# A change to a kernel

A Trainium2 kernel in Tile for eight cores. Each change is traced through the code before it is run; then its result is given, and at the end why.

## The inputs

From the reference program:

~~~python
kernel_name = 'mk_recurrent_d1_jaxref_r4_8a3611'
~~~

The reference program's inputs, by name, type and shape, before any split over the cores:

~~~text
L0_attn_x: bfloat16 [1, 4096, 256]
L0_attn_time_decay: bfloat16 [256]
L0_attn_time_first: bfloat16 [256]
L0_attn_time_mix_k: bfloat16 [1, 1, 256]
L0_attn_time_mix_v: bfloat16 [1, 1, 256]
L0_attn_time_mix_r: bfloat16 [1, 1, 256]
L0_attn_Wk: bfloat16 [256, 256]
L0_attn_Wv: bfloat16 [256, 256]
L0_attn_Wr: bfloat16 [256, 256]
L0_attn_Wo: bfloat16 [256, 256]
L0_ffn_cn_w1: bfloat16 [256, 256]
L0_ffn_cn_b1: bfloat16 [256]
L0_ffn_cn_w2: bfloat16 [256, 128]
L0_ffn_cn_b2: bfloat16 [128]
L0_ffn_cn_w3: bfloat16 [128, 64]
L0_ffn_cn_b3: bfloat16 [64]
L0_ffn_cn_w4: bfloat16 [64, 1]
L0_ffn_cn_b4: bfloat16 [1]
L0_ffn_gc_w1: bfloat16 [256, 128]
L0_ffn_gc_b1: bfloat16 [128]
L0_ffn_gc_w2: bfloat16 [128, 64]
L0_ffn_gc_b2: bfloat16 [64]
L0_ffn_gc_w3: bfloat16 [64, 1]
L0_ffn_gc_b3: bfloat16 [1]
L0_ffn_adaptive_range: bfloat16 [1]
~~~

## The kernel

This version passes the check below.

~~~python
import numpy as np
import ml_dtypes
from concourse import mybir
import concourse.bass as bass
from concourse.masks import make_identity
from concourse.libnrt import PhysicalAddress, get_dma_mask_from_physical, logical_to_physical_core_id
A = mybir.AluOpType
F = mybir.ActivationFunctionType
AX = mybir.AxisListType.X
f32 = mybir.dt.float32
bf = mybir.dt.bfloat16
LNEXP_SET = "natural_log_exp_and_others"
GELU_SET = "gelu_and_others"
EXP_SET = "exp_and_others"
def input_shard_spec():
    return {"L0_attn_x": (None, ("core_a", "core_b", "hbm"), None)}
def _rank_table():
    t = np.zeros((8, 128, 32), np.float32)
    for r in range(8):
        e = np.zeros((8, 2), np.float32)
        if r:
            e[r - 1] = 1.0
        t[r, :, 0:16] = e.reshape(-1)
        for j in range(8):
            t[r, :, 16 + j] = 512.0 * (r - 1 - j) if j < r else 0.0
            t[r, :, 24 + j] = 0.0 if j < r else 1e38
    return t
def _ramp_rows():
    n = 511 - np.arange(512)
    r = np.zeros((4, 512), np.float32)
    r[0::2] = 256 * (n // 256)
    r[1::2] = n % 256
    return r
def kernel(tc, ins, outs):
    nc = tc.nc
    with nc.allow_low_precision(reason="bf16 intermediates of a bf16 kernel"), tc.manual_schedule():
        _body(tc, nc, ins, outs[0])
def _body(tc, nc, ins, out):
    V, S, T, G, Y = nc.vector, nc.scalar, nc.tensor, nc.gpsimd, nc.sync
    I = {k.replace("L0_attn_", "").replace("L0_ffn_", ""): v[(slice(None),) * len(v.shape)] for k, v in ins.items()}
    RG = [list(range(8))]
    with tc.sbuf_pool(name="s", bufs=1) as P, \
            tc.psum_pool(name="pk", bufs=2) as PK, \
            tc.psum_pool(name="pr", bufs=1) as PR, \
            tc.psum_pool(name="ph", bufs=1) as PH, \
            tc.psum_pool(name="pm", bufs=3) as PM:
        def sb(name, shape, dt=bf):
            return P.tile(shape, dt, name=name)
        def mm(name, shape, dt=f32):
            return PM.tile(shape, dt, name=name, tag="mm")
        dump = PR.tile([128, 128], f32, name="dump", tag="tiny")
        def tiny(name, shape):
            return PR.tile(shape, f32, name=name, tag="tiny")
        def warm(n):
            for _ in range(n):
                T.matmul(dump[:, 0:128], lhsT=ident[:], rhs=ident[:], start=True, stop=True)
        xt = sb("xt", [128, 4, 256])
        xv = I["x"][0].rearrange("(n p) c -> p n c", p=128)
        Y.dma_start(out=xt[:, 2:4], in_=xv[:, 2:4])
        Y.dma_start(out=xt[:, 0:2], in_=xv[:, 0:2])
        W = {}
        def loadw(n):
            W[n] = sb("w_" + n, [128, 2, 256])
            Y.dma_start(out=W[n][:], in_=I[n].rearrange("(c p) d -> p c d", p=128))
        stA = sb("stA", [10, 128])
        stB = sb("stB", [7, 128])
        V.memset(stB[:], 0.0)
        def loadrow(q, t_, row, n):
            a = I[n]
            a = a[0, 0] if len(a.shape) == 3 else a
            q.dma_start(out=t_[row:row + 2, :], in_=a.rearrange("(c p) -> c p", p=128))
        loadrow(Y, stA, 4, "time_mix_k")
        loadw("Wk")
        loadrow(Y, stA, 6, "time_mix_v")
        loadrow(Y, stA, 8, "time_mix_r")
        loadw("Wv")
        loadw("Wr")
        loadw("cn_w1")
        gw1 = sb("gw1", [128, 2, 128])
        Y.dma_start(out=gw1[:], in_=I["gc_w1"].rearrange("(c p) d -> p c d", p=128))
        w2 = sb("w2", [128, 2, 128])
        Y.dma_start(out=w2[:], in_=I["cn_w2"].rearrange("(c p) d -> p c d", p=128))
        w3 = sb("w3", [128, 2, 128])
        V.memset(w3[:], 0.0)
        for h in range(2):
            Y.dma_start(out=w3[:, h, h * 64:h * 64 + 64], in_=I["cn_w3"])
        gw2 = sb("gw2", [128, 64])
        Y.dma_start(out=gw2[:], in_=I["gc_w2"])
        b1r = sb("b1r", [128, 128])
        V.memset(b1r[:], 0.0)
        Y.dma_start(out=b1r[0:2, :], in_=I["cn_b1"].rearrange("(c p) -> c p", p=128))
        brow = sb("brow", [1, 4])
        for n, w, row in (("cn_b2", 128, 0), ("gc_b1", 128, 1), ("cn_b3", 64, 2), ("gc_b2", 64, 3)):
            Y.dma_start(out=stB[row:row + 1, 0:w], in_=I[n].unsqueeze(0))
        Y.dma_start(out=stB[2:3, 64:128], in_=I["cn_b3"].unsqueeze(0))
        for n, row, o in (("cn_w4", 4, 0), ("gc_w3", 5, 0), ("cn_w4", 6, 64)):
            Y.dma_start(out=stB[row:row + 1, o:o + 64], in_=I[n].rearrange("p o -> o p"))
        for i, n in enumerate(("cn_b4", "gc_b3", "adaptive_range")):
            Y.dma_start(out=brow[:, i:i + 1], in_=I[n].unsqueeze(0))
        loadw("Wo")
        S.preload_act_table_set(LNEXP_SET)
        tenth = sb("tenth", [128, 1], f32)
        V.memset(tenth[:], 0.1)
        eps = sb("eps", [128, 1], f32)
        V.memset(eps[:], 1e-5)
        ones = sb("ones", [128, 256])
        V.memset(ones[:], 1.0)
        sgn = sb("sgn", [128, 2], f32)
        V.memset(sgn[0:64, 0:1], -1.0)
        V.memset(sgn[64:128, 0:1], 1.0)
        V.memset(sgn[0:64, 1:2], 1.0)
        V.memset(sgn[64:128, 1:2], -1.0)
        ident = sb("ident", [128, 128])
        make_identity(nc, ident[:])
        warm(30)
        loadrow(G, stA, 0, "time_decay")
        loadrow(G, stA, 2, "time_first")
        pid = G.partition_id()
        tab = sb("tab", [128, 32], f32)
        tdram = nc.inline_tensor(_rank_table(), "rank_table")
        G.dma_start(out=tab[:], in_=tdram[bass.ds(pid, 1)].rearrange("o p k -> (o p) k"))
        rrow = sb("rrow", [128, 512])
        V.memset(rrow[:], 0.0)
        w4r = sb("w4r", [128, 2, 128])
        V.memset(w4r[:], 0.0)
        rdram = nc.inline_tensor(_ramp_rows().astype(ml_dtypes.bfloat16), "ramp_rows")
        G.dma_start(out=rrow[0:4, :], in_=rdram[:, :])
        st = sb("st", [128, 4, 6], f32)
        mv = sb("mv", [128, 4, 2], f32)
        lnv = sb("lnv", [128, 4], f32)
        rstd = sb("rstd", [128, 4], f32)
        xn = sb("xn", [128, 4, 256])
        xT = sb("xT", [128, 2, 514])
        zero = sb("zero", [128, 1], f32)
        V.memset(zero[:], 0.0)
        def stats(h):
            for i in (2 * h, 2 * h + 1):
                V.bn_stats(st[:, i], xt[:, i])
            for i in (2 * h, 2 * h + 1):
                V.bn_aggr(mv[:, i], st[:, i])
            hs = slice(2 * h, 2 * h + 2)
            S.activation(lnv[:, hs], mv[:, hs, 1], F.Ln, bias=eps[:])
            S.activation(rstd[:, hs], lnv[:, hs], F.Exp, scale=-0.5)
        def norm_tile(i):
            V.tensor_scalar(xn[:, i], xt[:, i], mv[:, i, 0:1], rstd[:, i:i + 1], A.subtract, A.mult)
            tp = mm(f"tp{i}", [128, 2, 128], bf)
            for c in range(2):
                T.transpose(tp[:, c], xn[:, i, c * 128:(c + 1) * 128], ident[:])
            return tp
        def evac(i, tp):
            V.tensor_copy(xT[:, :, 2 + i * 128:130 + i * 128], tp[:])
        WA, WB = {}, {}
        col = sb("col", [128, 10], f32)
        om = sb("om", [128, 6], f32)
        def wtrans(n, c, pool=None):
            tp = mm(f"t{n}{c}", [128, 256], bf) if pool is None else PH.tile([128, 256], bf, name=f"t{n}{c}", tag=pool)
            for d in range(2):
                T.transpose(tp[:, d * 128:(d + 1) * 128], W[n][:, d, c * 128:(c + 1) * 128], ident[:])
            return tp
        def wevac(q, n, c, tp):
            if c == 0:
                WA[n] = sb("A" + n, [128, 2, 256])
                WB[n] = sb("B" + n, [128, 2, 256])
            S.activation(WA[n][:, c], tp[:], F.Copy, scale=col[:, 4 + 2 * q + c:5 + 2 * q + c])
            S.activation(WB[n][:, c], tp[:], F.Copy, scale=om[:, 2 * q + c:2 * q + c + 1])
        mine1 = sb("mine1", [128, 2], f32)
        stats(1)
        V.bn_stats(st[:, 0], xt[:, 0])
        V.bn_stats(st[:, 1], xt[:, 1])
        colp = mm("colp", [128, 10])
        T.matmul(colp[:], lhsT=stA[:], rhs=ident[0:10, 0:10], start=True, stop=True)
        S.activation(col[:], colp[:], F.Copy)
        S.activation(om[:], colp[:, 4:10], F.Copy, scale=-1.0, bias=1.0)
        t3 = norm_tile(3)
        t2 = norm_tile(2)
        V.bn_aggr(mv[:, 0], st[:, 0])
        V.bn_aggr(mv[:, 1], st[:, 1])
        S.activation(lnv[:, 0:2], mv[:, 0:2, 1], F.Ln, bias=eps[:])
        S.activation(rstd[:, 0:2], lnv[:, 0:2], F.Exp, scale=-0.5)
        V.tensor_copy(mine1[:], t3[:, :, 127])
        ev1 = sb("ev1", [128, 8, 2], f32)
        with tc.collective(replica_groups=RG, shared_outs=[ev1[:]], sems=1) as cc:
            inc = cc.remote_dma_broadcast_einops(ev1[:], mine1[:], remote_sem=cc.sems[0], repeat="R p f -> S p R f")
            cc.wait_inc(cc.sems[0], inc, acquire=[ev1[:]])
        wk0 = wtrans("Wk", 0, "h10")
        wk1 = wtrans("Wk", 1, "h11")
        evac(3, t3)
        ew0 = sb("ew0", [128, 2], f32)
        S.activation(ew0[:], col[:, 0:2], F.Exp)
        wevac(0, "Wk", 0, wk0)
        t1 = norm_tile(1)
        evac(2, t2)
        t0 = norm_tile(0)
        evac(1, t1)
        wevac(0, "Wk", 1, wk1)
        evac(0, t0)
        wn0 = sb("wn0", [128, 2], f32)
        G.tensor_scalar(wn0[:], ew0[:], -1.0, None, A.mult)
        w4c = sb("w4c", [128, 2, 4])
        wb = wn0[:].unsqueeze(2).to_broadcast([128, 2, 2])
        G.tensor_copy(w4c[:, :, 0:2], wb)
        G.tensor_tensor(w4c[:, :, 2:4], wb, w4c[:, :, 0:2], A.subtract)
        w4p = mm("w4p", [4, 2, 128], bf)
        wn = sb("wn", [128, 2], f32)
        G.tensor_tensor(wn[:], w4c[:, :, 0], w4c[:, :, 2], A.add)
        smp = tiny("smp", [128, 2])
        for c in range(2):
            for i in range(4):
                T.matmul(smp[:, c:c + 1], lhsT=xn[:, i, c * 128:(c + 1) * 128], rhs=ones[:, 0:1], start=(i == 0), stop=(i == 3))
        wv0 = wtrans("Wv", 0, "h10")
        for c in range(2):
            T.transpose(w4p[:, c], w4c[:, c], ident[:])
        S.activation(w4r[0:4], w4p[:], F.Copy)
        wevac(1, "Wv", 0, wv0)
        wv1 = wtrans("Wv", 1, "h11")
        wevac(1, "Wv", 1, wv1)
        for c in range(2):
            wevac(2, "Wr", c, wtrans("Wr", c))
        ind = sb("ind", [128, 512])
        G.memset(ind[:], 0.0)
        G.memset(ind[0:2, :], 1.0)
        G.affine_select(out=ind[0:2, :], in_=ind[0:2, :], compare_op=A.is_ge, fill=0.0, base=0, pattern=[[1, 512]], channel_multiplier=-256)
        G.affine_select(out=ind[0:2, :], in_=ind[0:2, :], compare_op=A.is_ge, fill=0.0, base=255, pattern=[[-1, 512]], channel_multiplier=256)
        k = [PK.tile([128, 512], f32, name=f"k{c}", tag="k") for c in range(2)]
        def proj(dst, n, c, ramp=False):
            cs_ = slice(c * 128, (c + 1) * 128)
            for i in range(2):
                T.matmul(dst, lhsT=WA[n][:, i, cs_], rhs=xT[:, i, 2:514], start=(i == 0), stop=False, skip_group_check=True)
            for i in range(2):
                T.matmul(dst, lhsT=WB[n][:, i, cs_], rhs=xT[:, i, 1:513], start=False, stop=(i == 1 and not ramp), skip_group_check=True)
            if ramp:
                T.matmul(dst, lhsT=w4r[:, c], rhs=rrow[:], start=False, stop=True, skip_group_check=True)
        pr1 = sb("pr1", [128, 8, 2], f32)
        V.tensor_tensor(pr1[:], ev1[:], tab[:, 0:16].rearrange("p (j f) -> p j f", j=8), A.mult)
        V.tensor_reduce(xT[:, :, 1], pr1[:].rearrange("p j f -> p f j"), AX, A.add)
        proj(k[0][:], "Wk", 0, ramp=True)
        proj(k[1][:], "Wk", 1, ramp=True)
        w1 = W["cn_w1"]
        w1t = sb("w1t", [128, 2, 256])
        V.tensor_scalar(w1t[:, 0], w1[:, 1], sgn[:, 0:1], None, A.mult)
        V.tensor_scalar(w1t[:, 1], w1[:, 0], sgn[:, 1:2], None, A.mult)
        X1 = sb("X1", [128, 4, 256])
        X2 = sb("X2", [128, 4, 256])
        def xpair(dst, wm, h):
            xp = mm(f"xp{h}", [128, 2, 256])
            for j in range(2):
                i = 2 * h + j
                for c in range(2):
                    T.matmul(xp[:, j], lhsT=xT[:, c, 2 + i * 128:130 + i * 128], rhs=wm[:, c], start=(c == 0), stop=(c == 1))
            return xp
        M = sb("M", [128, 2, 513], f32)
        mine2 = sb("mine2", [128, 8], f32)
        mx1 = sb("mx1", [128, 1], f32)
        we = sb("we", [128, 2, 512])
        v = sb("v", [128, 2, 512])
        junk = sb("junk", [128, 512])
        V.memset(M[:, :, 0], -1e38)
        ew = sb("ew", [128, 2], f32)
        V.tensor_scalar(ew[:], wn[:], -1.0, None, A.mult)
        sgb = sb("sgb", [128, 2], f32)
        V.tensor_tensor(sgb[:], wn[:], col[:, 2:4], A.add)
        V.tensor_scalar(sgb[:], sgb[:], -0.5, None, A.mult)
        WD = sb("WD", [128, 2, 8], f32)
        for c in range(2):
            V.scalar_tensor_tensor(WD[:, c], tab[:, 16:24], ew[:, c:c + 1], tab[:, 24:32], A.mult, A.add)
        V.tensor_copy(mine2[:, 6:8], smp[:])
        def mscan(c):
            V.tensor_tensor_scan(M[:, c, 1:513], zero[:].to_broadcast([128, 512]), k[c][:], -1e38, A.add, A.max)
        mscan(0)
        V.tensor_scalar(mine2[:, 0:1], M[:, 0, 512:513], -1.0, None, A.mult)
        V.tensor_reduce(mx1[:], k[1][:], AX, A.max)
        V.tensor_scalar(mine2[:, 3:4], mx1[:], -1.0, None, A.mult)
        vps = []
        for c in range(2):
            vp = mm(f"v{c}", [128, 512])
            proj(vp[:], "Wv", c)
            vps.append(vp)
        S.activation(we[:, 0], k[0][:], F.Exp, bias=mine2[:, 0:1], accum_out=mine2[:, 2:3])
        V.tensor_copy(v[:, 0], vps[0][:])
        S.activation(we[:, 1], k[1][:], F.Exp, bias=mine2[:, 3:4], accum_out=mine2[:, 5:6])
        for c in range(2):
            V.tensor_tensor_reduce(junk[:], we[:, c], vps[c][:], 1.0, 0.0, A.mult, A.add, accum_out=mine2[:, 3 * c + 1:3 * c + 2])
        tw = sb("tw", [128, 4, 256])
        for dst_, src_, sg_ in ((0, 128, 1.0), (64, 192, -1.0), (128, 0, -1.0), (192, 64, 1.0)):
            G.tensor_scalar(tw[:, :, dst_:dst_ + 64], xn[:, :, src_:src_ + 64], sg_, None, A.mult)
        ev2 = sb("ev2", [128, 8, 8], f32)
        with tc.collective(replica_groups=RG, shared_outs=[ev2[:]], sems=1) as cc:
            inc = cc.remote_dma_broadcast_einops(ev2[:], mine2[:], remote_sem=cc.sems[0], repeat="R p f -> S p R f")
            cc.wait_inc(cc.sems[0], inc, acquire=[ev2[:]])
        S.preload_act_table_set(GELU_SET)
        h1 = [PH.tile([128, 2, 256], f32, name=f"h1{h}", tag=f"h1{h}") for h in range(2)]
        def h1_init(h):
            T.matmul(h1[h][:].rearrange("p a b -> p (a b)"), lhsT=b1r[:], rhs=ind[:], start=True, stop=False, skip_group_check=True)
            for o in range(2):
                for c in range(2):
                    T.matmul(h1[h][:, o], lhsT=w1[:, c, o * 128:(o + 1) * 128], rhs=xT[:, c, 2 + h * 256:258 + h * 256], start=False, stop=False, skip_group_check=True)
        h1_init(0)
        cbp = tiny("cbp", [128, 10])
        T.matmul(cbp[:, 0:7], lhsT=stB[:], rhs=ident[0:7, 0:7], start=True, stop=True)
        T.matmul(cbp[:, 7:10], lhsT=ones[0:1, 0:128], rhs=brow[0:1, 0:3], start=True, stop=True)
        def wo_t(c):
            tp = mm(f"tWo{c}", [128, 256], bf)
            for d in range(2):
                T.transpose(tp[:, d * 128:(d + 1) * 128], W["Wo"][:, d, c * 128:(c + 1) * 128], ident[:])
            return tp
        h1_init(1)
        cb = sb("cb", [128, 4], f32)
        V.tensor_copy(cb[:], cbp[:, 0:4])
        w4b = sb("w4b", [128, 3])
        V.tensor_copy(w4b[:], cbp[:, 4:7])
        sc = sb("sc", [128, 4], f32)
        V.tensor_scalar(sc[:, 0:2], cbp[:, 7:9], 0.5, None, A.mult)
        V.tensor_scalar(sc[:, 2:3], cbp[:, 9:10], 0.3, None, A.mult)
        V.tensor_scalar(sc[:, 3:4], cbp[:, 9:10], 0.7, None, A.mult)
        mscan(1)
        e = sb("e", [128, 2, 512], f32)
        ea = sb("ea", [128, 2, 512], f32)
        eb = sb("eb", [128, 2, 512], f32)
        A2 = sb("A2", [128, 2, 512], f32)
        B2 = sb("B2", [128, 2, 512])
        th = sb("th", [128, 2, 512], f32)
        sg = sb("sg", [128, 2, 512])
        sr = sb("sr", [128, 2, 512])
        thr = sb("thr", [128, 2, 512])
        WoT = sb("WoT", [128, 2, 256])
        PQ = sb("PQ", [128, 2, 2], f32)
        pq8 = sb("pq8", [128, 2, 2, 8], f32)
        pS = sb("pS", [128, 2, 513])
        qS = sb("qS", [128, 2, 513])
        gm = sb("gm", [128, 2])
        gms = sb("gms", [128, 2], f32)
        NL = sb("NL", [128, 2, 8], f32)
        nO = sb("nO", [128, 2], f32)
        wt = sb("wt", [128, 2, 8], f32)
        Cc = sb("Cc", [128, 2], f32)
        e4 = ev2[:, :, 0:6].rearrange("p j (c s) -> p c s j", c=2)
        bv = sb("bv", [128, 2, 512])
        HS = (slice(0, 256), slice(256, 512))
        def scan(dst, c, h, data, init):
            V.tensor_tensor_scan(dst[:, c, 1 + 256 * h:257 + 256 * h], A2[:, c, HS[h]], data[:, c, HS[h]], init, A.mult, A.add)
        cs = sb("cs", [128, 3, 4], f32)
        cd = sb("cd", [128, 4], f32)
        negc = sb("negc", [128, 4], f32)
        g1 = sb("g1", [128, 2, 2, 256])
        g2 = sb("g2", [128, 2, 256])
        g3 = sb("g3", [128, 256])
        t4 = sb("t4", [128, 3, 4], f32)
        dg1 = sb("dg1", [128, 4, 128])
        dg2 = sb("dg2", [128, 4, 128])
        uu = sb("uu", [128, 4, 4], f32)
        base = sb("base", [128, 1], f32)
        num = sb("num", [128, 2, 512])
        den = sb("den", [128, 2, 512])
        qm = sb("qm", [128, 2, 512])
        gh1 = sb("gh1", [128, 1])
        gh2 = sb("gh2", [64, 1])
        thg = sb("thg", [128, 1], f32)
        def cyc_a(cy, h):
            if cy:
                for j in range(2):
                    t_ = 2 * h + j
                    for o in range(2):
                        osl = slice(o * 128, (o + 1) * 128)
                        dst = h1[h][:, o, j * 128:(j + 1) * 128]
                        if cy == 1:
                            T.matmul(dst, lhsT=X2[:, t_, osl], rhs=dg1[:, t_], start=False, stop=False, skip_group_check=True)
                        else:
                            T.matmul(dst, lhsT=X2[:, t_, osl], rhs=dg2[:, t_], start=False, stop=False, skip_group_check=True)
                            T.matmul(dst, lhsT=X1[:, t_, osl], rhs=dg2[:, t_], start=False, stop=True, skip_group_check=True)
            S.activation(g1[:, h], h1[h][:], F.Gelu)
        def cyc_b(cy, h):
            hp = mm(f"h2{cy}{h}", [128, 256])
            for c in range(2):
                T.matmul(hp[:], lhsT=w2[:, c], rhs=g1[:, h, c], start=(c == 0), stop=(c == 1))
            S.activation(g2[:, h], hp[:], F.Gelu, bias=cb[:, 0:1])
        def cyc_c(cy):
            hp = mm(f"h3{cy}", [128, 256])
            for h in range(2):
                T.matmul(hp[:], lhsT=w3[:, h], rhs=g2[:, h], start=(h == 0), stop=(h == 1))
            S.activation(g3[:], hp[:], F.Gelu, bias=cb[:, 2:3])
        arI = sb("arI", [128, 128])
        baseI = sb("baseI", [128, 128])
        up = sb("up", [128, 2, 4], f32)
        uq = sb("uq", [128, 2, 4], f32)
        def cyc_d(cy):
            h4p = mm(f"h4{cy}", [128, 4])
            for j in range(2):
                T.matmul(h4p[:, j:4:2], lhsT=g3[:, j * 128:(j + 1) * 128], rhs=w4b[:, 0:3:2], start=True, stop=True)
            S.activation(t4[:, cy], h4p[:], F.Tanh, scale=0.5, bias=sc[:, 0:1])
        def cyc_e1(h):
            for t_ in (2 * h, 2 * h + 1):
                V.scalar_tensor_tensor(dg2[:, t_], arI[:], t4[:, 1, t_:t_ + 1], baseI[:], A.mult, A.add)
        def mixers():
            G.tensor_scalar(cs[:, 1], t4[:, 1], sc[:, 2:3], base[:, 0:1], A.mult, A.add)
            G.tensor_tensor(uu[:, 0], negc[:], cs[:, 1], A.subtract)
            G.tensor_tensor(cd[:], negc[:], cs[:, 1], A.mult)
            G.tensor_tensor(uu[:, 2], cs[:, 0], cs[:, 1], A.add)
            G.tensor_scalar(uu[:, 1], cd[:], 1.0, None, A.add)
            G.tensor_scalar(up[:], uu[:, 0:2], sc[:, 2:3], None, A.mult)
            G.tensor_scalar(uq[:], uu[:, 0:2], base[:, 0:1], None, A.mult)
            G.tensor_tensor(uq[:], uq[:], uu[:, 1:3], A.add)
        def cyc_e2a():
            V.tensor_tensor(ab2[:], up[:], t4[:, 2].unsqueeze(1).to_broadcast([128, 2, 4]), A.mult)
        def cyc_e2b():
            V.tensor_tensor(ab3[:], ab2[:], uq[:], A.add)
        def diag3(ev, od, q=None):
            for t_ in ev:
                V.tensor_scalar(dg3[:, 0, t_], ident[:], ab3[:, 0, t_:t_ + 1], None, A.mult)
            for t_ in od:
                if q is None:
                    S.activation(dg3[:, 1, t_], ident[:], F.Copy, scale=ab3[:, 1, t_:t_ + 1])
                else:
                    q.tensor_scalar(dg3[:, 1, t_], ident[:], ab3[:, 1, t_:t_ + 1], None, A.mult)
        def rmul(i):
            ts_ = slice(i * 128, i * 128 + 128)
            V.tensor_tensor(rw[:, :, ts_], nd[:, :, ts_], rp[:, ts_].unsqueeze(1).to_broadcast([128, 2, 128]), A.mult)
        ab2 = sb("ab2", [128, 2, 4], f32)
        ab3 = sb("ab3", [128, 2, 4], f32)
        dg3 = sb("dg3", [128, 2, 4, 128])
        def sigma_th(c, h):
            S.activation(th[:, c, HS[h]], e[:, c, HS[h]], F.Tanh, scale=0.5, bias=sgb[:, c:c + 1])
        def sigma_sg(h, c=slice(0, 2)):
            G.tensor_scalar(sg[:, c, HS[h]], th[:, c, HS[h]], 0.5, 0.5, A.mult, A.add)
        def ndiff(h):
            G.tensor_tensor(num[:, :, HS[h]], pS[:, :, HS[h]], v[:, :, HS[h]], A.subtract)
        def nmul(h, m, c=slice(0, 2), q=G):
            q.tensor_tensor(num[:, c, HS[h]], num[:, c, HS[h]], m[:, c, HS[h]], A.mult)
        def nadd(h):
            G.tensor_tensor(num[:, :, HS[h]], num[:, :, HS[h]], v[:, :, HS[h]], A.add)
        def dqm(h):
            V.tensor_scalar(qm[:, :, HS[h]], qS[:, :, HS[h]], 1.0, None, A.subtract)
        def dden(h, hs=None):
            hs = HS[h] if hs is None else hs
            V.tensor_tensor(den[:, :, hs], qm[:, :, hs], sg[:, :, hs], A.mult)
        den1 = sb("den1", [128, 2, 256])
        dd = sb("dd", [128, 256], f32)
        rp = sb("rp", [128, 256])
        nd = sb("nd", [128, 2, 256])
        rd = sb("rd", [128, 2, 512])
        rw = sb("rw", [128, 2, 512])
        pp = sb("pp", [128, 128], f32)
        ri = sb("ri", [128, 128], f32)
        def spread(i):
            V.tensor_tensor(rp[:, i * 128:(i + 1) * 128], ri[:], dd[:, (1 - i) * 128:(2 - i) * 128], A.mult)
        def rwkv(i):
            ts_ = slice(i * 128, i * 128 + 128)
            sp = mm(f"sp{i}", [128, 256])
            for c in range(2):
                T.matmul(sp[:], lhsT=rw[:, c, ts_], rhs=WoT[:, c], start=(c == 0), stop=(c == 1))
            return sp
        def combine():
            V.tensor_reduce(gms[:], ev2[:, :, 6:8].rearrange("p j f -> p f j"), AX, A.add)
            V.tensor_scalar(gm[:], gms[:], 1.0 / 4096, None, A.mult)
            V.tensor_tensor(NL[:], e4[:, :, 0], WD[:], A.add)
            V.tensor_reduce(nO[:], NL[:], AX, A.min)
            V.scalar_tensor_tensor(Cc[:], ew[:], -512.0, nO[:], A.mult, A.subtract)
            V.tensor_tensor(wt[:], NL[:], nO[:].unsqueeze(2).to_broadcast([128, 2, 8]), A.subtract)
        def gap(c):
            V.scalar_tensor_tensor(e[:, c], M[:, c, 0:512], Cc[:, c:c + 1], k[c][:], A.max, A.subtract)
            if c == 0:
                V.tensor_scalar(ea[:, c], e[:, c], 0.0, None, A.min)
            G.tensor_scalar(eb[:, c], e[:, c], 0.0, None, A.max)
        def decay(c):
            S.activation(B2[:, c], eb[:, c], F.Exp, scale=-1.0)
            S.activation(A2[:, c], ea[:, c], F.Exp)
        def dg1_(t_):
            V.tensor_scalar(dg1[:, t_], ident[:], cs[:, 0, t_:t_ + 1], None, A.mult)
        def thr_(c):
            S.activation(thr[:, c], rps[c][:], F.Tanh, scale=0.5)
        cyc_a(0, 0)
        S.activation(v[:, 1], vps[1][:], F.Copy)
        cyc_a(0, 1)
        combine()
        cyc_b(0, 0)
        S.activation(WoT[:, 1], wo_t(1)[:], F.Copy, scale=0.5)
        cyc_b(0, 1)
        gcp0 = tiny("gcp0", [128, 1])
        for c in range(2):
            T.matmul(gcp0[:], lhsT=gw1[:, c], rhs=gm[:, c:c + 1], start=(c == 0), stop=(c == 1))
        S.activation(gh1[:], gcp0[:], F.Gelu, bias=cb[:, 1:2])
        S.activation(WoT[:, 0], wo_t(0)[:], F.Copy, scale=0.5)
        G.tensor_scalar(arI[:], ident[:], sc[:, 2:3], None, A.mult)
        gap(0)
        cyc_c(0)
        gcp1 = tiny("gcp1", [64, 1])
        T.matmul(gcp1[:], lhsT=gw2[:], rhs=gh1[:], start=True, stop=True)
        S.activation(gh2[:], gcp1[:], F.Gelu, bias=cb[0:64, 3:4])
        cyc_d(0)
        gap(1)
        gcp2 = tiny("gcp2", [128, 1])
        T.matmul(gcp2[:], lhsT=w4b[0:64, 1:2].to_broadcast([64, 128]), rhs=gh2[:], start=True, stop=True)
        S.activation(thg[:], gcp2[:], F.Tanh, scale=0.5, bias=sc[:, 1:2])
        x20 = xpair(X2, w1t, 0)
        S.preload_act_table_set(LNEXP_SET)
        S.activation(wt[:], wt[:], F.Exp, scale=-1.0)
        V.tensor_scalar(base[:], thg[:], sc[:, 3:4], 0.1, A.mult, A.add)
        V.tensor_copy(X2[:, 0:2], x20[:])
        V.tensor_scalar(cs[:, 0], t4[:, 0], sc[:, 2:3], base[:, 0:1], A.mult, A.add)
        V.tensor_scalar(ea[:, 1], e[:, 1], 0.0, None, A.min)
        decay(0)
        decay(1)
        x21 = xpair(X2, w1t, 1)
        V.tensor_tensor(pq8[:], e4[:, :, 1:3], wt[:].unsqueeze(2).to_broadcast([128, 2, 2, 8]), A.mult)
        dg1_(0)
        V.tensor_reduce(PQ[:], pq8[:], AX, A.add)
        G.tensor_scalar(negc[:], cs[:, 0], -1.0, None, A.mult)
        G.tensor_copy(pS[:, :, 0], PQ[:, :, 0])
        rps = []
        for c in range(2):
            rt = PK.tile([128, 512], f32, name=f"r{c}", tag="k")
            proj(rt[:], "Wr", c)
            rps.append(rt)
        S.preload_act_table_set(GELU_SET)
        V.tensor_tensor(bv[:, 0], B2[:, 0], v[:, 0], A.mult)
        dg1_(1)
        G.tensor_tensor(bv[:, 1, HS[0]], B2[:, 1, HS[0]], v[:, 1, HS[0]], A.mult)
        G.tensor_copy(qS[:, :, 0], PQ[:, :, 1])
        G.tensor_tensor(bv[:, 1, HS[1]], B2[:, 1, HS[1]], v[:, 1, HS[1]], A.mult)
        G.tensor_scalar(baseI[:], ident[:], base[:, 0:1], None, A.mult)
        scan(pS, 0, 0, bv, PQ[:, 0, 0:1])
        V.tensor_copy(X2[:, 2:4], x21[:])
        dg1_(2)
        dg1_(3)
        scan(qS, 0, 0, B2, PQ[:, 0, 1:2])
        scan(pS, 1, 0, bv, PQ[:, 1, 0:1])
        ndiff(0)
        scan(qS, 1, 0, B2, PQ[:, 1, 1:2])
        scan(pS, 0, 1, bv, pS[:, 0, 256:257])
        scan(pS, 1, 1, bv, pS[:, 1, 256:257])
        dqm(0)
        dump2 = tiny("dump2", [128, 512])
        def keep(n):
            for _ in range(n):
                T.matmul(dump2[:], lhsT=ident[:], rhs=xT[:, 0, 2:514], start=True, stop=True)
        cyc_a(1, 0)
        x10 = xpair(X1, w1, 0)
        keep(3)
        cyc_a(1, 1)
        cyc_b(1, 0)
        cyc_b(1, 1)
        sigma_th(0, 0)
        sigma_sg(0, 0)
        nmul(0, sg, 0)
        cyc_c(1)
        x11 = xpair(X1, w1, 1)
        sigma_th(1, 0)
        sigma_sg(0, 1)
        nmul(0, sg, 1)
        nadd(0)
        cyc_d(1)
        keep(1)
        for j in range(2):
            S.activation(X1[:, j], x10[:, j], F.Copy, scale=negc[:, j:j + 1])
        for j in range(2):
            V.tensor_scalar(X1[:, 2 + j], x11[:, j], negc[:, 2 + j:3 + j], None, A.mult)
        cyc_e1(0)
        cyc_e1(1)
        thr_(0)
        mixers()
        dden(0)
        scan(qS, 0, 1, B2, qS[:, 0, 256:257])
        V.tensor_scalar(den1[:], den[:, :, 0:256], 1.0, None, A.add)
        scan(qS, 1, 1, B2, qS[:, 1, 256:257])
        V.tensor_tensor(dd[:], den1[:, 0], den1[:, 1], A.mult)
        cyc_a(2, 0)
        cyc_a(2, 1)
        cyc_b(2, 0)
        cyc_b(2, 1)
        thr_(1)
        V.tensor_scalar(sr[:, 0], thr[:, 0], 0.5, 0.5, A.mult, A.add)
        nmul(0, sr, 0)
        V.tensor_tensor(pp[:], dd[:, 0:128], dd[:, 128:256], A.mult)
        V.reciprocal(ri[:], pp[:])
        V.tensor_scalar(sr[:, 1], thr[:, 1], 0.5, 0.5, A.mult, A.add)
        nmul(0, sr, 1)
        ndiff(1)
        keep(1)
        cyc_c(2)
        keep(1)
        sigma_th(0, 1)
        cyc_d(2)
        keep(4)
        sigma_th(1, 1)
        sigma_sg(1)
        nmul(1, sg)
        nadd(1)
        cyc_e2a()
        spread(0)
        cyc_e2b()
        V.tensor_tensor(nd[:, 0], num[:, 0, 0:256], den1[:, 1], A.mult)
        diag3((0, 1), (0, 1, 2))
        diag3((2, 3), ())
        diag3((), (3,), V)
        V.tensor_tensor(nd[:, 1], num[:, 1, 0:256], den1[:, 0], A.mult)
        spread(1)
        rmul(0)
        dqm(1)
        tz = sb("tz", [128, 2, 512])
        gz = sb("gz", [128, 4, 256])
        ot = [sb(f"ot{i}", [128, 256]) for i in range(4)]
        sgt = sb("sgt", [128, 4, 256])
        def gates(h):
            zp = PK.tile([128, 2, 256], f32, name=f"z{h}", tag="k")
            for j in range(2):
                T.matmul(zp[:, j], lhsT=dg3[:, 0, 2 * h + j], rhs=xn[:, 2 * h + j], start=True, stop=False)
                T.matmul(zp[:, j], lhsT=dg3[:, 1, 2 * h + j], rhs=tw[:, 2 * h + j], start=False, stop=True)
            S.activation(tz[:, h], zp[:].rearrange("p a b -> p (a b)"), F.Tanh, scale=0.5)
            return zp
        def gate(i, zp):
            h, j = divmod(i, 2)
            V.scalar_tensor_tensor(gz[:, i], tz[:, h, j * 256:(j + 1) * 256], 1.0, zp[:, j], A.add, A.mult)
        def weigh(i, sp):
            V.tensor_tensor(sgt[:, i], sp[:], gz[:, i], A.mult)
        def resid(i):
            V.tensor_tensor(ot[i][:], sgt[:, i], xt[:, i], A.add)
        z0 = gates(0)
        z1 = gates(1)
        sp0 = rwkv(0)
        rmul(1)
        keep(2)
        sp1 = rwkv(1)
        keep(2)
        T2, T3 = slice(256, 384), slice(384, 512)
        def nsr(ts_):
            V.tensor_tensor(num[:, :, ts_], num[:, :, ts_], sr[:, :, ts_], A.mult)
        def rmul_late(ts_):
            V.tensor_tensor(rw[:, :, ts_], num[:, :, ts_], rd[:, :, ts_], A.mult)
        gate(0, z0)
        dden(1, T2)
        weigh(0, sp0)
        dden(1, T3)
        resid(0)
        gate(1, z0)
        nsr(T2)
        weigh(1, sp1)
        nsr(T3)
        resid(1)
        ld = sb("ld", [128, 2, 256], f32)
        S.preload_act_table_set(LNEXP_SET)
        for ts_ in (T2, T3):
            lo = slice(ts_.start - 256, ts_.stop - 256)
            S.activation(ld[:, :, lo], den[:, :, ts_], F.Ln, bias=1.0)
            S.activation(rd[:, :, ts_], ld[:, :, lo], F.Exp, scale=-1.0)
        rmul_late(T2)
        sp2 = rwkv(2)
        gate(2, z1)
        weigh(2, sp2)
        rmul_late(T3)
        sp3 = rwkv(3)
        resid(2)
        gate(3, z1)
        weigh(3, sp3)
        resid(3)
        rc = [sb(f"rc{i}", [128, 7, 256]) for i in range(4)]
        ov = out[0].rearrange("(r n p) c -> n p r c", r=8, p=128)
        with tc.collective(replica_groups=RG, shared_outs=[r_[:] for r_ in rc], sems=4) as cc:
            for arm in tc.SwitchCoreId([mybir.EngineType.Pool, mybir.EngineType.SP], n=512):
                r = arm.logical % 8
                first = arm.logical - r
                par = arm.node_id_4 & 1
                dst = logical_to_physical_core_id(first, par, trn_type="TRN2")
                if r == 0:
                    tot = sum(bin(get_dma_mask_from_physical(logical_to_physical_core_id(first + q, par, trn_type="TRN2"), dst)).count("1") for q in range(1, 8))
                    cc.wait_entry_barrier(synchronizes=[r_[:] for r_ in rc])
                    for i in range(4):
                        Y.dma_start(out=ov[i][:, 0], in_=ot[i][:])
                        cc.wait_inc(cc.sems[i], tot, acquire=[rc[i][:]])
                        Y.dma_start(out=ov[i][:, 1:8], in_=rc[i][:])
                else:
                    pa = PhysicalAddress.from_phys(dst, node_id=arm.node_id_4)
                    mask = get_dma_mask_from_physical(int(arm) % 128, dst)
                    for i in range(4):
                        cc.remote_dma(rc[i][:, r - 1], ot[i][:], remote_sem=cc.sems[i], pid=pa.pnc, routing_id=pa.rid, dma_engine_mask=mask)
~~~

## The check

Each version is built for the chip and then run in the instruction-level simulator with its race detector on. The run must end, and the outputs must be finite and agree with the reference within bounds. A version can fail by a data race, a semaphore race, a deadlock, NaN or inf, wrong values, a read of memory that it has not written, or a refusal by the build. The simulator fills memory that was never written with NaN and refuses most reads of bytes that still belong to an earlier tile. Tile gives a tile its slot at its first write; tiles of one tag take their slots in the order in which the code first writes them, while other ready work may be reordered; a deadlock over slots is found when the kernel is built.

## Change 1, to the kernel above

~~~diff
--- before.py
+++ after.py
@@ -551,11 +551,10 @@
         keep(1)
         for j in range(2):
             S.activation(X1[:, j], x10[:, j], F.Copy, scale=negc[:, j:j + 1])
-        for j in range(2):
-            V.tensor_scalar(X1[:, 2 + j], x11[:, j], negc[:, 2 + j:3 + j], None, A.mult)
+        S.activation(X1[:, 3], x11[:, 1], F.Copy, scale=negc[:, 3:4])
+        V.tensor_scalar(X1[:, 2], x11[:, 0], negc[:, 2:3], None, A.mult)
         cyc_e1(0)
         cyc_e1(1)
-        thr_(0)
         mixers()
         dden(0)
         scan(qS, 0, 1, B2, qS[:, 0, 256:257])
@@ -566,32 +565,33 @@
         cyc_a(2, 1)
         cyc_b(2, 0)
         cyc_b(2, 1)
-        thr_(1)
+        thr_(0)
+        V.tensor_tensor(pp[:], dd[:, 0:128], dd[:, 128:256], A.mult)
         V.tensor_scalar(sr[:, 0], thr[:, 0], 0.5, 0.5, A.mult, A.add)
         nmul(0, sr, 0)
-        V.tensor_tensor(pp[:], dd[:, 0:128], dd[:, 128:256], A.mult)
         V.reciprocal(ri[:], pp[:])
+        keep(1)
+        cyc_c(2)
+        keep(1)
+        thr_(1)
+        cyc_d(2)
+        keep(4)
+        sigma_th(0, 1)
+        cyc_e2a()
         V.tensor_scalar(sr[:, 1], thr[:, 1], 0.5, 0.5, A.mult, A.add)
         nmul(0, sr, 1)
         ndiff(1)
-        keep(1)
-        cyc_c(2)
-        keep(1)
-        sigma_th(0, 1)
-        cyc_d(2)
-        keep(4)
+        cyc_e2b()
+        spread(0)
+        diag3((0, 1), (0, 1, 2))
         sigma_th(1, 1)
-        sigma_sg(1)
-        nmul(1, sg)
-        nadd(1)
-        cyc_e2a()
-        spread(0)
-        cyc_e2b()
-        V.tensor_tensor(nd[:, 0], num[:, 0, 0:256], den1[:, 1], A.mult)
-        diag3((0, 1), (0, 1, 2))
         diag3((2, 3), ())
         diag3((), (3,), V)
+        V.tensor_tensor(nd[:, 0], num[:, 0, 0:256], den1[:, 1], A.mult)
         V.tensor_tensor(nd[:, 1], num[:, 1, 0:256], den1[:, 0], A.mult)
+        V.tensor_scalar(sg[:, :, HS[1]], th[:, :, HS[1]], 0.5, 0.5, A.mult, A.add)
+        T2, T3 = slice(256, 384), slice(384, 512)
+        nmul(1, sg)
         spread(1)
         rmul(0)
         dqm(1)
@@ -616,25 +616,22 @@
         z0 = gates(0)
         z1 = gates(1)
         sp0 = rwkv(0)
+        def rmul_late(ts_):
+            V.tensor_tensor(rw[:, :, ts_], num[:, :, ts_], rd[:, :, ts_], A.mult)
+        gate(0, z0)
         rmul(1)
         keep(2)
         sp1 = rwkv(1)
         keep(2)
-        T2, T3 = slice(256, 384), slice(384, 512)
-        def nsr(ts_):
-            V.tensor_tensor(num[:, :, ts_], num[:, :, ts_], sr[:, :, ts_], A.mult)
-        def rmul_late(ts_):
-            V.tensor_tensor(rw[:, :, ts_], num[:, :, ts_], rd[:, :, ts_], A.mult)
-        gate(0, z0)
+        weigh(0, sp0)
         dden(1, T2)
-        weigh(0, sp0)
-        dden(1, T3)
         resid(0)
         gate(1, z0)
-        nsr(T2)
+        dden(1, T3)
         weigh(1, sp1)
-        nsr(T3)
+        V.tensor_tensor(num[:, :, HS[1]], num[:, :, HS[1]], v[:, :, HS[1]], A.add)
         resid(1)
+        nmul(1, sr, q=V)
         ld = sb("ld", [128, 2, 256], f32)
         S.preload_act_table_set(LNEXP_SET)
         for ts_ in (T2, T3):
@@ -643,12 +640,11 @@
             S.activation(rd[:, :, ts_], ld[:, :, lo], F.Exp, scale=-1.0)
         rmul_late(T2)
         sp2 = rwkv(2)
-        gate(2, z1)
+        gate(3, z1)
+        rmul_late(T3)
         weigh(2, sp2)
-        rmul_late(T3)
         sp3 = rwkv(3)
         resid(2)
-        gate(3, z1)
         weigh(3, sp3)
         resid(3)
         rc = [sb(f"rc{i}", [128, 7, 256]) for i in range(4)]
~~~

### Trace

1. The diff in order.
 - Hunk 1: the second `X1` scaling pair is split. `X1[:, 3]` goes to ScalarE with `scale=negc[:, 3:4]`, `X1[:, 2]` stays on VectorE, and the early `thr_(0)` goes. Buffers: `X1`, `x11` (tag "mm"), `negc`, `thr`.
 - Hunk 2: `thr_(0)` and `thr_(1)` move later. `pp`, `sr`, `cyc_c(2)`, `cyc_d(2)`, `sigma_th`, `cyc_e2a`, `cyc_e2b`, `spread(0)` and `diag3` are reordered. `sigma_sg(1)` becomes one VectorE `tensor_scalar` on `sg`, `nadd(1)` goes, and `T2, T3` are defined here.
 - Hunk 3: `rmul_late` and `gate(0, z0)` move up, and `nsr` goes. The add of `v` into `num` half 1 is now on VectorE, followed by `nmul(1, sr, q=V)`.
 - Hunk 4: `gate(2, z1)` goes, `gate(3, z1)` takes its place, the later `gate(3, z1)` goes, and `rmul_late(T3)` moves above `weigh(2, sp2)`. Buffers: `gz`, `sgt`, `rw`, and `z1` (tag "k").

2. Hunk 1, new ScalarE operand. Does `S.activation(X1[:, 3], x11[:, 1], F.Copy, scale=negc[:, 3:4])` read what the removed pass read? With j=1 the old line was `X1[:, 2 + 1] = x11[:, 1] * negc[:, 3:4]`. Indices agree, and `X1[:, 2]` uses `x11[:, 0]` and `negc[:, 2:3]`, which is j=0. The operands are PSUM in, bf16 SBUF out, with a [128,1] fp32 scale, the form used one line above for `X1[:, j]`; the Trainium skill's ScalarE page allows per-partition pointer scales and PSUM inputs. Both engines now read the one bank of `x11`, and the PSUM page says two reading engines collide there. Tile serializes two engines on one bank of a tensor, so this closes.

3. Hunk 2, `thr_`. `thr_(c)` reads `rps[c]`, which holds a "k" slot (`bufs=2`: r0, r1). The next "k" tiles are z0 and z1, first written in `gates(0)` and `gates(1)`. Both `thr_` calls still come before those in code order, so the release of r0 and r1 does not wait on anything after z0. `sr[:, 0]` reads `thr[:, 0]` after `thr_(0)`, and `sr[:, 1]` follows `thr_(1)`. Closed.

4. `pp`, `ri` and `spread(0)`: `dd` is written before `cyc_a(2, 0)`, `pp` before `V.reciprocal(ri[:], pp[:])`, and `spread(0)` comes later. `ab2` comes from `cyc_e2a` after `cyc_d(2)` writes `t4[:, 2]`, `ab3` follows in `cyc_e2b`, and `diag3` follows that. All are written before use.

5. "mm" slots. Does the changed order wedge the three buffers? h3 of `cyc_c(2)` is freed by its Gelu, h4 of `cyc_d(2)` by its Tanh, then sp0 is freed by `weigh(0, sp0)`, sp1 by `weigh(1, sp1)`, sp2 and sp3 by their weighs. `weigh(0, sp0)` stands well before `sp3 = rwkv(3)` and does not depend on it. x11's readers are both in hunk 1, ahead of cycle 2's tiles. No cycle.

6. The `num` chain for half 1. `ndiff(1)` gives p−v. Next `sigma_th(0, 1)` and `sigma_th(1, 1)` fill `th[:, :, 256:512]`, and the VectorE line gives 0.5·th+0.5 in `sg`, the same formula as `sigma_sg(1)`. `nmul(1, sg)` on GpSimd multiplies, and `V.tensor_tensor(num[:, :, HS[1]], ..., v[:, :, HS[1]], A.add)` stands for `nadd(1)`. `nmul(1, sr, q=V)` covers 256:512, which was T2 plus T3 in `nsr`. Then `rmul_late` reads `num`. The sequence (diff, ×sg, +v, ×sr) is complete, and each step depends on the last through tracked tiles. Half 0 keeps `nmul(0, sr, 0)` and `nmul(0, sr, 1)` before `nd`. Closed.

7. `dden(1, T2)` and `dden(1, T3)` read `qm` after `dqm(1)` and `sg` after its new write, and both write `den` before the `F.Ln` loop. `rmul_late` is defined before its calls, and `T2, T3` before theirs. Closed.

8. Hunk 4, the gates. Who writes each slice of `gz`? The only writer is `gate`: `V.scalar_tensor_tensor(gz[:, i], tz[:, h, ...], 1.0, zp[:, j], A.add, A.mult)`. Calls by hand in the new text: `gate(0, z0)` in hunk 3 (i=0, h=0, j=0), `gate(1, z0)` (i=1, h=0, j=1), and `gate(3, z1)` in hunk 4 (i=3, h=1, j=1). The old `gate(2, z1)` carries a minus sign, and the replacement has index 3, not 2. Could an unprinted line hold a second call? Hunk 2 ends at line 598 in both files and hunk 3 starts at 616 in both, so that gap is unchanged and holds the `tz`, `gz`, `ot`, `sgt` allocations and the definitions. The gap before hunk 4 holds only `lo = ...` and the `ld` activation. Neither calls `gate`.

9. Readers of `gz`: `weigh(i, sp)` is `V.tensor_tensor(sgt[:, i], sp[:], gz[:, i], A.mult)`, called for i = 0, 1, 2, 3. At i=2 it reads `gz[:, 2]`, 256 bf16 columns on 128 partitions, elements 512 to 767 of each partition's row. No instruction writes them. `gz` is a one-time tile of pool "s" with `bufs=1` and its own name, so no earlier tile of that tag supplies bytes either.

10. Consequence. `weigh(2, sp2)` always executes, on every core and every schedule. Unwritten bytes hold NaN, and a version can fail by a read of memory that it has not written. The read itself comes before any such output. The removed gate also means z1's half j=0 is read only by the Tanh, which is harmless for slots.

11. Weighing. The ScalarE/VectorE split, the slot order and the recomposed `num` chain close. The fault is certain: `gz[:, 2]` is read without a writer. It is met at `weigh(2, sp2)` as a read of never-written memory. The forecast is a failure as an uninitialised read.

Verdict before the run: it reads memory that it has not written, or goes out of bounds (chance of passing: 2 in 100).

### Result

The version read memory that it had not written, or went out of bounds.

~~~text
concourse.bass_interp.WorkerFailure: Worker process crashed during simulation: 1 (exit code 1), 2 (exit code 1), 3 (exit code 1), 4 (exit code 1), 5 (exit code 1), 6 (exit code 1), 7 (exit code 1), 8 (exit code 1)
Worker 1 raised RuntimeError: Attempt to read data for sbuf tensor gz_715 (id: 122) accessed memory that's uninitialized
(The other workers' errors are in this exception's `raised`, and on stderr.)
~~~

## Trying a fix

Steps 8 to 10 found this fault: the message's gz_715 is `gz`, and the uninitialized read fits `weigh(2, sp2)` reading `gz[:, 2]` after the change dropped `gate(2, z1)`. The repair must supply that gate after `z1` and ahead of the weigh; `gate(3, z1)` keeps its new place.

~~~diff
--- before.py
+++ after.py
@@ -641,4 +641,5 @@
         rmul_late(T2)
         sp2 = rwkv(2)
+        gate(2, z1)
         gate(3, z1)
         rmul_late(T3)
~~~

All four slices of `gz` now have a writer ahead of their weigh. The restored gate reads `tz[:, 1, 0:256]` and `zp[:, 0]` of `z1`, both filled in `gates(1)`, and takes no new slot or space. `z1` is the last tile of its tag, so one more reader delays no other tile. A second fault in the reordered `num`, `sg` and `sr` chain could have been hidden, but each step there still has its producer ahead of it. Chance of passing: 94 in 100.

The patched version passed the check.

The run confirms that the restored call cures the fault: `gz[:, 2]` now has its writer before `weigh(2, sp2)`, with no check loosened; the patched version was not run on a chip. The call adds no order beyond the producer that the weigh needs. It gives up only the removal of that gate; `gate(3, z1)` and `rmul_late(T3)` stay early. The other hunks passed together, and none was proven alone.

## Why change 1 failed

The deciding rule comes from the stated check and from the message: a VectorE read, such as this one, of SBUF memory that the version has not written fails. `gate` is the only writer of `gz` and writes one slice per call, so each `weigh` needs its own earlier call. In the passing kernel `gate(2, z1)` stood directly before `weigh(2, sp2)`.

The output on a chip would be wrong too (not run): by the code, `sgt[:, 2]` would be a product with leftover SBUF bytes, and `resid(2)` carries it to `ot[2]` and the output.

The trace in hindsight. Step 9 decided it, resting on step 8's count of the `gate` calls. Step 8 also relied on context between hunks that the diff leaves out, and the full kernel text bears it out.

Two details are false and change nothing. Step 8 says hunk 2 ends at line 598; by its header it ends at line 597 in both files (566 + 32 - 1 and 565 + 33 - 1), so the gap is lines 598 to 615. Step 6 puts both `sigma_th` calls after `ndiff(1)`; in the changed order `sigma_th(0, 1)` stands before it, which is harmless because one writes `th` and the other `num`.

The first result settles that the uninitialized read comes before any NaN output. The patched version differs from the failing one only by the restored call and passes, so the build and the simulator accepted the slot order of step 5, the `num` chain of step 6 and the split `X1` scaling of step 2.

To carry over. When a change moves or removes calls to a helper that writes one indexed slice each, list the index of every remaining call and check that every slice that is read has such a call ahead of the read.
